# A change to a kernel

A Trainium2 kernel in raw Bass. Each change is traced through the code before it is run; then its result is given, and at the end why.

## The inputs

From the reference program:

~~~python
kernel_name = 'mk_cond_seq_d2_seqx_r8_6b625c'
~~~

The reference program's inputs, by name, type and shape:

~~~text
x: float32 [16, 128, 144]
cond_1152: float32 [16, 144]
L0_cond_Wq: float32 [144, 144]
L0_cond_Wk: float32 [144, 144]
L0_cond_Wv: float32 [144, 144]
L0_cond_Wp: float32 [144, 144]
L0_cond_bp: float32 [144]
L0_cond_W1: float32 [144, 576]
L0_cond_b1: float32 [576]
L0_cond_W2: float32 [576, 144]
L0_cond_b2: float32 [144]
L0_cond_Wa: float32 [144, 864]
L0_cond_ba: float32 [864]
L1_cond_W_qkv: float32 [144, 432]
L1_cond_b_qkv: float32 [432]
L1_cond_W_proj: float32 [144, 144]
L1_cond_b_proj: float32 [144]
L1_cond_W_fc1: float32 [144, 576]
L1_cond_b_fc1: float32 [576]
L1_cond_W_fc2: float32 [576, 144]
L1_cond_b_fc2: float32 [144]
L1_cond_W_ada: float32 [144, 864]
L1_cond_b_ada: float32 [864]
~~~

## The kernel

This version passes the check below. Parts that the changes do not touch are left out, as marked.

~~~python
from contextlib import ExitStack
import concourse.bass as bass
from concourse import mybir
F32 = mybir.dt.float32
F16 = mybir.dt.float16
BF16 = mybir.dt.bfloat16
ALU = mybir.AluOpType
ACT = mybir.ActivationFunctionType
AX_X = mybir.AxisListType.X
B, T, D = 16, 128, 144
H = 16
HD = D // H
FF = 4 * D
EPS = 1e-6
PAIRS = B // 4
TOK = 2 * T
NJ, NG = 4, 4
SLOT = 128 // NJ
PARTS = 3 * HD
MROW = PARTS
MS = 64.0
UNITS = 2 * NJ
NPROB = 4
CH = 4
KR = 109
CAT = CH * KR
QK, VC = 2 * NG * 128, D
WCOLS = QK + VC + FF
WS = 16.0
HALF = D // 2
FCH = (FF + 127) // 128
FLAST = FF - 128 * (FCH - 1)
MOD = 6 * D
MREP = 96
WAY = ([("norm_stats", 0, 0.0), ("norm_rows", 0, 2.0), ("norm_parts", 0, 3.0), ("turn_h", 0, 4.2), ("v", 0, 6.0)]
# ... lines 36 to 43 left out
       + [("turn_h", 1, 35.7)] + [("hidden", i, 37.5 + i) for i in range(3)]
       + [("mlp_out", 0, 41.0)])
SPAN = 45.0
LAG = 22.5
def first_row(stream, pair):
    return 2 * (PAIRS * stream + pair)
def at(pair, per_pair, k):
    return pair * per_pair + k
def wait(eng, sem, value):
    if not (isinstance(value, int) and value <= 0):
        eng.wait_ge(sem, value)
def two_layer_kernel(nc, x, c_rep, w_cat, w_proj, w_fc2, w_ada, wmask, qkmask, batch_sel, out):
    ctx = ExitStack()
    with ctx:
        def sb(name, shape, dt):
            return ctx.enter_context(nc.sbuf_tensor(name, shape, dt))
        def sem(name):
            return ctx.enter_context(nc.semaphore(name))
        def per_layer(make, name):
            return [make(f"{name}{l}") for l in range(2)]
        ident = sb("ident", [128, 128], F32)
        ident16 = sb("ident16", [128, 128], F16)
        identb = sb("identb", [128, 128], BF16)
        causal = sb("causal", [128, NG, 128], BF16)
        sel = sb("sel", [MREP, B, 128], BF16)
        selc = sb("selc", [MREP, B], F32)
        wmask_sb = sb("wmask_sb", [KR, CH], F32)
        qkmask_sb = sb("qkmask_sb", [128, 2], F32)
        c_sb = sb("c_sb", [HALF + 1, 2, MREP], F32)
        sc_sb = sb("sc_sb", [HALF + 1, 2, MREP], F32)
        w_raw = sb("w_raw", [KR, CH, WCOLS], F32)
        w_t = sb("w_t", [KR, WCOLS], F16)
        w16 = [sb(f"w16_{l}", [KR, CH, WCOLS], F16) for l in range(2)]
        wp_sb = [sb(f"wp_sb{l}", [HALF + 1, 2, D], F32) for l in range(2)]
        w2_sb = [sb(f"w2_sb{l}", [128, FCH, D], F32) for l in range(2)]
        wa_sb = [sb(f"wa_sb{l}", [HALF + 1, 2, MOD], F32) for l in range(2)]
        mod_f = [sb(f"mod_f{l}", [MREP, MOD], F32) for l in range(2)]
        mod_r = sb("mod_r", [MREP, MOD], F32)
        mod_b = [sb(f"mod_b{l}", [MREP, MOD], BF16) for l in range(2)]
        x_in = [sb(f"x_in{l}", [128, 2, D], F32) for l in range(2)]
        x_mid = [sb(f"x_mid{l}", [128, 2, D], F32) for l in range(2)]
        x_next = [sb(f"x_next{l}", [128, 2, D], F32) for l in range(2)]
        x_fin = [sb(f"x_fin{l}", [128, 2, D], F32) for l in range(2)]
# ... lines 87 to 99 left out
        qkT = [sb(f"qkT{l}", [128, 2 * NG, TOK], F16) for l in range(2)]
# ... lines 101 to 108 left out
        ffT = [sb(f"ffT{l}", [128, FCH, TOK], F32) for l in range(2)]
        ps = [ctx.enter_context(nc.psum_tensor(f"ps{l}", [128, 4, 512], F32)) for l in range(2)]
        const_in, sel_in, c_in = sem("const_in"), sem("sel_in"), sem("c_in")
        wraw_in = per_layer(sem, "wraw_in")
        wa_in, wp_in = per_layer(sem, "wa_in"), per_layer(sem, "wp_in")
        zeroed, ident_ok, consts_ok, ones_ok = sem("zeroed"), sem("ident_ok"), sem("consts_ok"), sem("ones_ok")
        sel_ok, silu_ok = sem("sel_ok"), sem("silu_ok")
        w_lo = per_layer(sem, "w_lo")
        w_ok = per_layer(sem, "w_ok")
        ada_ps, ada_sb = per_layer(sem, "ada_ps"), per_layer(sem, "ada_sb")
        ada_one, ada_split = per_layer(sem, "ada_one"), per_layer(sem, "ada_split")
        mod_ok = per_layer(sem, "mod_ok")
        x_loaded, y_stored = per_layer(sem, "x_loaded"), per_layer(sem, "y_stored")
        mod_ps = per_layer(sem, "mod_ps")
        st_done = per_layer(sem, "st_done")
        aggr_begun = per_layer(sem, "aggr_begun")
# ... lines 125 to 154 left out
        xmid_ok = per_layer(sem, "xmid_ok")
# ... lines 156 to 158 left out
        block = ctx.enter_context(nc.Block())
        lead = [(t + l * SPAN, 0, l, name, k) for l in range(2) for name, k, t in WAY]
        follow = [(t + LAG, 1, l, name, k) for t, _, l, name, k in lead]
        within = sorted(lead + [e for e in follow if e[0] < 2 * SPAN])
        over = sorted((t - 2 * SPAN, st, l, name, k) for t, st, l, name, k in follow if t >= 2 * SPAN)
        def turns(eng, step):
            for _, st, l, name, k in within:
                step(name, k, l, st, 0, l)
            with eng.Fori(1, PAIRS) as i:
                for t, st, l, name, k in sorted(within + [(t, 2, l, name, k) for t, _, l, name, k in over]):
                    if st == 2:
                        step(name, k, l, 1, i - 1, 2 * (i - 1) + l)
                    else:
                        step(name, k, l, st, i, 2 * i + l)
            for _, st, l, name, k in over:
                step(name, k, l, st, PAIRS - 1, 2 * (PAIRS - 1) + l)
        @block.sync
        def _(sp):
            sp.dma_start(c_sb[:, :, :], c_rep).then_inc(c_in, 16)
            sp.dma_start(wmask_sb[:, :], wmask).then_inc(const_in, 16)
            sp.dma_start(qkmask_sb[:, :], qkmask).then_inc(const_in, 16)
            sp.dma_start(selc[:, :], batch_sel).then_inc(sel_in, 16)
            for st in range(2):
                sp.sem_inc(y_stored[st], 16)
            for l in range(2):
                sp.dma_start(wa_sb[l][:, :, :], w_ada[l]).then_inc(wa_in[l], 16)
                if l == 1:
                    sp.wait_ge(w_ok[0], CH)
                sp.dma_start(w_raw[:, :, :], w_cat[l]).then_inc(wraw_in[l], 16)
                sp.dma_start(wp_sb[l][:, :, :], w_proj[l]).then_inc(wp_in[l], 16)
                sp.dma_start(w2_sb[l][:, :, :], w_fc2[l]).then_inc(wp_in[l], 16)
            def step(stage, k, layer, st, it, turn):
                if stage == "maxima":
                    b = k
                    sp.wait_ge(mT_sb[st], at(turn, 2, b + 1))
                    sp.dma_start(qkT[st][MROW:128:SLOT, 0:NG, b * T:(b + 1) * T],
                                 mrow[st][b][:, :, :]).then_inc(m_moved[st][b], 16)
                if stage == "mlp_out" and layer == 1:
                    sp.wait_ge(xout_ok[st], at(turn, 1, 1))
                    sp.dma_start(out[bass.ds(first_row(st, it), 2), :, :].rearrange("b t d -> t b d"),
                                 x_fin[st][:, :, :]).then_inc(y_stored[st], 16)
            turns(sp, step)
            for st in range(2):
                sp.wait_ge(y_stored[st], at(PAIRS, 16, 16))
        @block.gpsimd
        def _(pool):
            nc.gpsimd.memset(ident[:, :], 0.0).then_inc(zeroed, 1)
            nc.gpsimd.memset(causal[:, :, :], 0.0).then_inc(zeroed, 1)
            nc.gpsimd.memset(minus_half[:, :], -0.5).then_inc(zeroed, 1)
            nc.gpsimd.memset(eps_sb[:, :], EPS).then_inc(zeroed, 1)
            pool.wait_ge(zeroed, 4)
            nc.gpsimd.affine_select(out=ident[:, :], in_=ident[:, :], compare_op=ALU.not_equal, fill=1.0,
                                    base=0, pattern=[[-1, 128]], channel_multiplier=1).then_inc(ident_ok, 1)
            nc.gpsimd.affine_select(out=causal[:, :, :], in_=causal[:, :, :], compare_op=ALU.is_ge, fill=-1e30,
                                    base=0, pattern=[[0, NG], [-1, 128]], channel_multiplier=1).then_inc(ident_ok, 1)
            def step(stage, k, layer, st, it, turn):
                if stage == "norm_stats" and k == 0 and layer == 0:
                    wait(pool, xmid_ok[st], at(turn, 1, -1))
                    pool.dma_start(x_in[st][:, :, :],
                                   x[bass.ds(first_row(st, it), 2), :, :].rearrange("b t d -> t b d")
                                   ).then_inc(x_loaded[st], 16)
                if stage == "norm_stats":
                    n = k
                    pool.wait_ge(mv_done[st], at(turn, 4, 2 * n + 2))
                    nc.gpsimd.tensor_tensor(veps[st][:, :], mv[st][:, :, 1], eps_sb[:, :], ALU.add).then_inc(veps_done[st], 1)
                    pool.wait_ge(veps_done[st], at(turn, 2, n + 1))
                    nc.gpsimd.tensor_tensor(rstd[st][:, :], veps[st][:, :], minus_half[:, :], ALU.pow).then_inc(rstd_done[st], 1)
                if stage == "weight" and layer == 0:
                    pool.wait_ge(exp_ok[st], at(turn, UNITS, k + 1))
                    pool.sem_inc(cut_begun[st], 1)
                    p = probs[st][:, k % NPROB, :, :]
                    nc.gpsimd.affine_select(out=p, in_=p, compare_op=ALU.is_ge, fill=0.0, base=0,
                                            pattern=[[0, NG], [1, 128]],
                                            channel_multiplier=-1).then_inc(cut_ok[st], 1)
            turns(pool, step)
        @block.scalar
        def _(act):
            act.wait_ge(c_in, 16)
            act.wait_ge(ones_ok, 1)
            nc.scalar.activation(sc_sb[0:HALF, :, :], c_sb[0:HALF, :, :], ACT.Silu).then_inc(silu_ok, 1)
            act.wait_ge(ident_ok, 2)
            nc.scalar.copy(ident16[:, :], ident[:, :]).then_inc(consts_ok, 1)
            nc.scalar.copy(identb[:, :], ident[:, :]).then_inc(consts_ok, 1)
            act.wait_ge(const_in, 32)
            for l in range(2):
                act.wait_ge(ada_ps[l], 1)
                nc.scalar.copy(mod_f[l][:, :].rearrange("p (a n) -> p a n", a=2),
                               ps[l][0:MREP, 0:2, 0:MOD // 2]).then_inc(ada_sb[l], 1)
                act.wait_ge(wraw_in[l], 16)
                for k in range(CH):
                    if CH * l + k > 0:
                        act.wait_ge(w_ok[(CH * l + k - 1) // CH], (CH * l + k - 1) % CH + 1)
                    nc.scalar.activation(w_t[:, :], w_raw[:, k, :], ACT.Copy,
                                         scale=wmask_sb[:, k:k + 1]).then_inc(w_lo[l], 1)
            def step(stage, k, layer, st, it, turn):
                if stage == "turn_h":
                    n = k
                    bank = 2 if n == 0 else 0
                    act.wait_ge(hT_ps[st], at(turn, 2, n + 1))
                    if n == 0:
                        wait(act, f_ps[st], at(turn, 3, 0))
# ... lines 260 to 302 left out
                if stage == "hidden":
# ... lines 304 to 309 left out
                    else:
                        o = ffT[st][0:FLAST, FCH - 1, :]
                        i = ps[st][0:FLAST, 3, 0:TOK]
                    nc.scalar.activation(o, i, func, scale=1.0 / WS).then_inc(f_sb[st], 1)
            turns(act, step)
        @block.vector
        def _(dve):
            nc.vector.memset(sc_sb[:, :, :], 1.0).then_inc(ones_ok, 1)
            for l in range(2):
                nc.vector.memset(h_cat[l][:, :, 3 * D:CAT], 1.0).then_inc(ones_ok, 1)
                nc.vector.memset(v_aug[l][:, :, :, HD], 1.0).then_inc(ones_ok, 1)
                nc.vector.memset(o_nat[l][:, :, :, HALF], 1.0).then_inc(ones_ok, 1)
                nc.vector.memset(ffT[l][64:128, FCH - 1, :], 1.0).then_inc(ones_ok, 1)
            dve.wait_ge(sel_in, 16)
            nc.vector.tensor_copy(sel[:, :, :], selc[:, :].unsqueeze(2).broadcast_to([MREP, B, 128])).then_inc(sel_ok, 1)
            dve.wait_ge(const_in, 32)
            def modulation(l):
                f, r, p = mod_f[l], mod_r, mod_b[l]
                if l == 1:
                    dve.wait_ge(mod_ok[0], 1)
                dve.wait_ge(ada_sb[l], 1)
                scales = f[:, :].rearrange("p (a s n) -> p a s n", a=2, s=3)[:, :, 1, :]
                nc.vector.tensor_scalar(scales, scales, 1.0, None, ALU.add).then_inc(ada_one[l], 1)
                dve.wait_ge(ada_one[l], 1)
                nc.vector.tensor_copy(p[:, :], f[:, :]).then_inc(ada_split[l], 1)
                dve.wait_ge(ada_split[l], 1)
                for q in (32, 64):
                    nc.vector.tensor_tensor(r[q:q + 32, :], f[q:q + 32, :], p[q:q + 32, :],
                                            ALU.subtract).then_inc(ada_split[l], 1)
                dve.wait_ge(ada_split[l], 3)
                for q in (32, 64):
                    nc.vector.tensor_copy(p[q:q + 32, :], r[q:q + 32, :]).then_inc(ada_split[l], 1)
                dve.wait_ge(ada_split[l], 5)
                nc.vector.tensor_tensor(f[64:96, :], r[64:96, :], p[64:96, :],
                                        ALU.subtract).then_inc(ada_split[l], 1)
                dve.wait_ge(ada_split[l], 6)
                nc.vector.tensor_copy(p[64:96, :], f[64:96, :]).then_inc(mod_ok[l], 1)
            for l in range(2):
                modulation(l)
                for k in range(CH):
                    dve.wait_ge(w_lo[l], k + 1)
                    nc.vector.scalar_tensor_tensor(out=w16[l][:, k, :], in0=w_raw[:, k, :], scalar=WS,
                                                   in1=w_t[:, :], op0=ALU.mult, op1=ALU.subtract).then_inc(w_ok[l], 1)
            def norm_stats(st, turn, n, x_sb, mod_at):
                for b in range(2):
                    nc.vector.bn_stats(out=stats[st][:, b, :], in_=x_sb[:, b, :]).then_inc(st_done[st], 1)
                dve.wait_ge(st_done[st], at(turn, 4, 2 * n + 2))
                dve.sem_inc(aggr_begun[st], 1)
                for b in range(2):
                    nc.vector.bn_aggr(out=mv[st][:, b, :], in_=stats[st][:, b, :]).then_inc(mv_done[st], 1)
                dve.wait_ge(mv_done[st], at(turn, 4, 2 * n + 2))
                dve.wait_ge(mod_ps[st], at(turn, 2, n + 1))
                for b in range(2):
                    nc.vector.scalar_tensor_tensor(out=ln_t[st][:, b, :], in0=x_sb[:, b, :], scalar=mv[st][:, b, 0:1],
                                                   in1=mod_at(b)[:, D:2 * D], op0=ALU.subtract,
                                                   op1=ALU.mult).then_inc(t_done[st], 1)
# ... lines 366 to 380 left out
            def residual(st, turn, n, x_sb, x_out, done):
                nc.vector.tensor_copy(gated[st][:, :, :],
                                      ps[st][:, 1, 0:2 * D].rearrange("p (b d) -> p b d", b=2)).then_inc(gated_ok[st], 1)
                dve.wait_ge(gated_ok[st], at(turn, 4, 2 * n + 1))
                nc.vector.tensor_tensor(gated[st][:, :, :], ps[st][:, 0, 0:2 * D].rearrange("p (b d) -> p b d", b=2),
                                        gated[st][:, :, :], ALU.mult).then_inc(gated_ok[st], 1)
                dve.wait_ge(gated_ok[st], at(turn, 4, 2 * n + 2))
                nc.vector.tensor_tensor(x_out[:, :, :], x_sb[:, :, :], gated[st][:, :, :], ALU.add).then_inc(done, 1)
            def step(stage, k, layer, st, it, turn):
                x_sb = ((x_in, x_next)[layer], x_mid)[k % 2][st]
                first = 2 * k
                if stage == "norm_stats":
                    if k == 1:
                        dve.wait_ge(xmid_ok[st], at(turn, 1, 1))
                    elif layer == 0:
                        dve.wait_ge(x_loaded[st], at(it, 16, 16))
                    else:
                        dve.wait_ge(xout_ok[st], at(turn, 1, 0))
                    norm_stats(st, turn, k, x_sb, lambda b: ps[st][:, first + b, :])
                if stage == "norm_rows":
                    norm_rows(st, turn, k, lambda b: ps[st][:, first + b, :])
                if stage == "norm_parts":
                    norm_parts(st, turn, k)
                if stage == "qk":
                    dve.wait_ge(qk_hi[st], at(turn, 4, k + 1))
                    wait(dve, st_ps[st], at(turn, UNITS, 0))
                    nc.vector.scalar_tensor_tensor(
                        out=qkT[st][:, 2 * k:2 * k + 2, :].rearrange("p g t -> p (g t)"),
                        in0=ps[st][:, k, :], scalar=1.0 / WS, in1=qk_lo[st][:, k, :],
                        op0=ALU.mult, op1=ALU.subtract).then_inc(qk_ok[st], 1)
                if stage == "score":
                    b, j = k // NJ, k % NJ
                    dve.wait_ge(s_ps[st], at(turn, UNITS, k + 1))
                    nc.vector.tensor_reduce(mx[st][:, b, j, :], ps[st][:, k % 4, :].rearrange("p (g k) -> p g k", g=NG),
                                            AX_X, ALU.max).then_inc(mx_ok[st], 1)
                    if j == NJ - 1:
                        dve.wait_ge(mx_ok[st], at(turn, UNITS, k + 1))
                        wait(dve, mT_ps[st], at(turn, 2, 0))
                        nc.vector.tensor_scalar(mneg[st][:, b, :, :], mx[st][:, b, :, :].rearrange("p j g -> p g j"),
                                                -1.0 / MS, None, ALU.mult).then_inc(mneg_ok[st], 1)
                if stage == "by_query":
                    b = k
                    dve.wait_ge(on_ps[st], at(turn, 2, b + 1))
                    heads = ps[st][:, 3 - b, :].rearrange("p (h s) -> p h s", h=H)
                    nc.vector.reciprocal(out=rden[st][:, b, :], in_=heads[:, :, HD]).then_inc(rden_ok[st], 1)
                    dve.wait_ge(rden_ok[st], at(turn, 2, b + 1))
                    wait(dve, onT_ps[st], at(turn, 2, 0))
                    for c in range(2):
                        hs = slice(c * H // 2, (c + 1) * H // 2)
                        nc.vector.tensor_tensor(
                            o_nat[st][:, b, c, 0:HALF].rearrange("p (h d) -> p h d", d=HD), heads[:, hs, 0:HD],
                            rden[st][:, b, hs].unsqueeze(2).broadcast_to([128, H // 2, HD]),
                            ALU.mult).then_inc(on_ok[st], 1)
                if stage == "project":
                    dve.wait_ge(pj_ps[st], at(turn, 1, 1))
                    residual(st, turn, 0, (x_in, x_next)[layer][st], x_mid[st], xmid_ok[st])
                if stage == "mlp_out":
                    dve.wait_ge(y_ps[st], at(turn, 1, 1))
                    if layer == 0:
                        residual(st, turn, 1, x_mid[st], x_next[st], xout_ok[st])
                    else:
                        dve.wait_ge(y_stored[st], at(it, 16, 16))
                        residual(st, turn, 1, x_mid[st], x_fin[st], xout_ok[st])
            turns(dve, step)
        @block.tensor
        def _(pe):
            pe.wait_ge(silu_ok, 1)
            for l in range(2):
                pe.wait_ge(wa_in[l], 16)
                for n in range(2):
                    for c in range(2):
                        last = nc.tensor.matmul(ps[l][0:MREP, n, 0:MOD // 2], sc_sb[:, c, :],
                                                wa_sb[l][:, c, n * MOD // 2:(n + 1) * MOD // 2],
                                                start=(c == 0), stop=(c == 1))
                last.then_inc(ada_ps[l], 1)
            pe.wait_ge(sel_ok, 1)
            pe.wait_ge(consts_ok, 2)
            pe.wait_ge(ones_ok, 9)
            def modulation(layer, st, it, at_b, cols):
                for b in range(2):
                    n = cols.stop - cols.start
                    last = nc.tensor.matmul(at_b(b), sel[:, bass.ds(first_row(st, it) + b, 1), :].rearrange("p a t -> p (a t)"),
                                            mod_b[layer][:, cols], start=True, stop=True)
                return last
            def transpose_h(st, bank):
                dst = ps[st][0:KR, bank, :].bitcast(F16).rearrange("p (c t) -> p c t", c=CH)
                for b in range(2):
                    for c in range(CH):
                        last = nc.tensor.transpose(dst[:, c, b * T:(b + 1) * T],
                                                   h_cat[st][:, b, c * KR:(c + 1) * KR], ident16[:, :])
                return last
            def stacked(out, layer, st, cols):
                for c in range(CH):
                    last = nc.tensor.matmul(out, w16[layer][:, c, cols], hT[st][:, c, :], start=(c == 0), stop=(c == CH - 1))
                return last
# ... lines 476 to 491 left out
            def scores_by_key(st, u):
                b, r = u // NJ, SLOT * (u % NJ)
                ts = slice(b * T, (b + 1) * T)
                for g in range(NG):
                    last = nc.tensor.matmul(ps[st][:, u % 2, g * 128:(g + 1) * 128],
                                            qkT[st][r:r + PARTS + 1, NG + g, ts], qkT[st][r:r + PARTS + 1, g, ts],
                                            start=True, stop=True, skip_group_check=True)
                last.then_inc(st_ps[st], 1)
            def values(st, u):
                b, j = u // NJ, u % NJ
                for g in range(NG):
                    last = nc.tensor.matmul(ps[st][SLOT * j:SLOT * j + HD + 1, 2, g * 128:(g + 1) * 128],
                                            v_aug[st][:, b, NJ * g + j, :], probs[st][:, u % NPROB, g, :],
                                            start=True, stop=True, skip_group_check=True)
                last.then_inc(av_ps[st], 1)
# ... lines 507 to 520 left out
            def step(stage, k, layer, st, it, turn):
# ... lines 522 to 525 left out
                if stage == "turn_h":
                    pe.wait_ge(hcat_ok[st], at(turn, 2, k + 1))
                    transpose_h(st, 2 if k == 0 else 0).then_inc(hT_ps[st], 1)
                if stage == "v":
                    pe.wait_ge(hT_sb[st], at(turn, 2, 1))
                    pe.wait_ge(w_ok[layer], CH)
                    for b in range(2):
                        for c in range(CH):
                            last = nc.tensor.matmul(ps[st][:, 3, b * D:(b + 1) * D], hT[st][:, c, b * T:(b + 1) * T],
                                                    w16[layer][:, c, QK:QK + D], start=(c == 0), stop=(c == CH - 1))
                    last.then_inc(v_ps[st], 1)
                if stage == "qk":
                    if k == 3:
# ... lines 539 to 574 left out
                if stage == "project":
# ... lines 576 to 585 left out
                    modulation(layer, st, it, lambda b: ps[st][:, 2 + b, 0:2 * D],
                               slice(3 * D, 5 * D)).then_inc(mod_ps[st], 1)
                if stage == "hidden":
                    if k == 0:
                        pe.wait_ge(hT_sb[st], at(turn, 2, 2))
                    for m in range(2 * k, min(2 * k + 2, FCH)):
                        rows = 128 if m < FCH - 1 else FLAST
                        w0 = QK + D + 128 * m
                        last = stacked(ps[st][0:rows, 1 + k, (m % 2) * TOK:(m % 2 + 1) * TOK], layer, st,
                                       slice(w0, w0 + rows))
                    last.then_inc(f_ps[st], 1)
                if stage == "mlp_out":
                    pe.wait_ge(f_sb[st], at(turn, 3, 1))
                    modulation(layer, st, it, lambda b: ps[st][:, 1, b * D:(b + 1) * D], slice(5 * D, 6 * D))
                    pe.wait_ge(f_sb[st], at(turn, 3, 3))
                    for b in range(2):
                        for m in range(FCH):
                            rows = 128 if m < FCH - 1 else FLAST + 1
                            last = nc.tensor.matmul(ps[st][:, 0, b * D:(b + 1) * D], ffT[st][0:rows, m, b * T:(b + 1) * T],
                                                    w2_sb[layer][0:rows, m, :], start=(m == 0), stop=(m == FCH - 1))
                    last.then_inc(y_ps[st], 1)
            turns(pe, step)
def _layout(inputs):
    import numpy as np
    f = {k: np.asarray(v) for k, v in inputs.items()}
    def slots(w, third):
        w = w.reshape(-1, NG, NJ, HD)
        o = np.zeros((w.shape[0], NG, NJ, SLOT), w.dtype)
        for p in range(3):
            o[..., p * HD:(p + 1) * HD] = w
        o[..., MROW] = third
        return o.reshape(w.shape[0], -1)
    def cat(wq, wk, wv, w1, bq, bk, bv, b1):
        w = np.concatenate([slots(wq, 0), slots(wk, 0), wv, w1], axis=1)
        hi = np.concatenate([slots(bq[None], 0), slots(bk[None], MS), bv[None], b1[None]], axis=1)
        lo = np.concatenate([slots(bq[None], 0), slots(bk[None], MS), bv[None], b1[None]], axis=1)
        rows = np.concatenate([w, w, w, hi, lo, np.zeros((CAT - 3 * D - 2, WCOLS), w.dtype)], axis=0)
        return np.ascontiguousarray(rows.reshape(CH, KR, WCOLS).transpose(1, 0, 2))
    def halves(w, bias):
        o = np.zeros((HALF + 1, 2, w.shape[1]), w.dtype)
        o[:HALF] = w.reshape(2, HALF, -1).transpose(1, 0, 2)
        o[HALF, 0] = bias
        return o
    def hidden(w, bias):
        o = np.zeros((FCH * 128, w.shape[1]), w.dtype)
        o[:FF] = w
        o[FF] = bias
        return np.ascontiguousarray(o.reshape(FCH, 128, -1).transpose(1, 0, 2))
    z = np.zeros(D, np.float32)
    wq, wk, wv = np.split(f["L1_cond_W_qkv"], 3, axis=1)
    bq, bk, bv = np.split(f["L1_cond_b_qkv"], 3)
    a = {"x": f["x"]}
    a["w_cat0"] = cat(f["L0_cond_Wq"], f["L0_cond_Wk"], f["L0_cond_Wv"], f["L0_cond_W1"], z, z, z, f["L0_cond_b1"])
    a["w_cat1"] = cat(wq, wk, wv, f["L1_cond_W_fc1"], bq, bk, bv, f["L1_cond_b_fc1"])
    a["w_proj0"] = halves(f["L0_cond_Wp"], f["L0_cond_bp"])
    a["w_proj1"] = halves(f["L1_cond_W_proj"], f["L1_cond_b_proj"])
    a["w_fc2_0"] = hidden(f["L0_cond_W2"], f["L0_cond_b2"])
    a["w_fc2_1"] = hidden(f["L1_cond_W_fc2"], f["L1_cond_b_fc2"])
    a["w_ada0"] = halves(f["L0_cond_Wa"], f["L0_cond_ba"])
    a["w_ada1"] = halves(f["L1_cond_W_ada"], f["L1_cond_b_ada"])
    c = f["cond_1152"]
    c_rep = np.zeros((HALF + 1, 2, MREP), c.dtype)
    for p in range(3):
        c_rep[:HALF, :, 32 * p:32 * p + B] = c.T.reshape(2, HALF, B).transpose(1, 0, 2)
    a["c_rep"] = c_rep
    r = np.arange(CAT).reshape(CH, KR).T
    low = ((r >= D) & (r < 2 * D)) | (r == 3 * D + 1)
    a["wmask"] = np.ascontiguousarray(np.where(low, WS, 0.0).astype(np.float32))
    slot = np.arange(128) % SLOT
    q_low = (slot >= 2 * HD) & (slot < 3 * HD)
    k_low = (slot >= HD) & (slot < 2 * HD)
    a["qkmask"] = np.stack([np.where(q_low, 1 / WS, 0.0), np.where(k_low, 1 / WS, 0.0)], axis=1).astype(np.float32)
    a["batch_sel"] = (np.arange(MREP)[:, None] % 32 == np.arange(B)[None]).astype(np.float32)
    return a
def kernel(**inputs):
    import concourse.bacc as bacc
    import numpy as np
    from concourse.bass_utils import run_bass_kernel_spmd
    nc = bacc.Bacc("TRN2", target_bir_lowering=False, num_devices=1)
    arrays = _layout(inputs)
    ap = {n: nc.dram_tensor(n + "_dram", a.shape, mybir.dt.from_np(a.dtype), kind="ExternalInput").ap()
          for n, a in arrays.items()}
    out = nc.dram_tensor("out_dram", (B, T, D), F32, kind="ExternalOutput").ap()
    two_layer_kernel(nc, ap["x"], ap["c_rep"], [ap["w_cat0"], ap["w_cat1"]], [ap["w_proj0"], ap["w_proj1"]],
                     [ap["w_fc2_0"], ap["w_fc2_1"]], [ap["w_ada0"], ap["w_ada1"]], ap["wmask"], ap["qkmask"],
                     ap["batch_sel"], out)
    r = run_bass_kernel_spmd(nc, [{n + "_dram": a for n, a in arrays.items()}], core_ids=[0])
    return np.asarray(r.results[0]["out_dram"])
~~~

## The check

Each version is built for the chip and then run in the instruction-level simulator with its race detector on. The run must end, and the outputs must be finite and agree with the reference within bounds. A version can fail by a data race, a semaphore race, a deadlock, NaN or inf, wrong values, a read of memory that it has not written, or a refusal by the build. The simulator fills memory that was never written with NaN and refuses most reads of bytes that still belong to an earlier tile. The race detector takes semaphore waits and drains, with what follows from them, as order. Queue order serves between TensorE's matmuls and transposes, except in the row-tile case below; on another engine it does not order a compute instruction's write after an earlier compute instruction's read, whatever the distance. It also counts as data races, when nothing orders them, two engines on one PSUM bank and 32-partition quadrant, reads included; two matmuls from different row tiles of one tiling mode into one bank and quadrant; and two Pool instructions in which different Q7 cores both read or both write the same 16 partitions, the cores being counted from each operand's start partition. A wait on an engine's compute instruction covers its earlier compute instructions. Most reads of SBUF or PSUM bytes last written under another tensor's name are refused, padding included.

## Change 1, to the kernel above

~~~diff
--- before.py
+++ after.py
@@ -24,8 +24,10 @@
 CH = 4
 KR = 109
 CAT = CH * KR
-QK, VC = 2 * NG * 128, D
-WCOLS = QK + VC + FF
+QK = 2 * NG * 128
+WCOLS = QK + D + FF
+RAWCOLS = 3 * D + FF
+BIAS_ROW = (3 * D) % KR
 WS = 16.0
 HALF = D // 2
 FCH = (FF + 127) // 128
@@ -44,6 +46,8 @@
        + [("turn_h", 1, 35.7)] + [("hidden", i, 37.5 + i) for i in range(3)]
        + [("mlp_out", 0, 41.0)])
 SPAN = 45.0
+FIRST = ([("weights", 4 + i, 12.0 + 2.5 * i) for i in range(4)] + [("ada", 1, 8.0)]
+         + [("weights", 8 + i, 23.0 + 2.0 * i) for i in range(8)])
 LAG = 22.5
 def first_row(stream, pair):
     return 2 * (PAIRS * stream + pair)
@@ -52,7 +56,7 @@
 def wait(eng, sem, value):
     if not (isinstance(value, int) and value <= 0):
         eng.wait_ge(sem, value)
-def two_layer_kernel(nc, x, c_rep, w_cat, w_proj, w_fc2, w_ada, wmask, qkmask, batch_sel, out):
+def two_layer_kernel(nc, x, c_rep, w_cat, w_proj, w_fc2, w_ada, wmask, qkmask, batch_sel, k_const, out):
     ctx = ExitStack()
     with ctx:
         def sb(name, shape, dt):
@@ -65,22 +69,21 @@
         ident16 = sb("ident16", [128, 128], F16)
         identb = sb("identb", [128, 128], BF16)
         causal = sb("causal", [128, NG, 128], BF16)
-        sel = sb("sel", [MREP, B, 128], BF16)
+        sel = sb("sel", [MREP, B, 128], F16)
         selc = sb("selc", [MREP, B], F32)
         wmask_sb = sb("wmask_sb", [KR, CH], F32)
         qkmask_sb = sb("qkmask_sb", [128, 2], F32)
         c_sb = sb("c_sb", [HALF + 1, 2, MREP], F32)
         sc_sb = sb("sc_sb", [HALF + 1, 2, MREP], F32)
-        w_raw = sb("w_raw", [KR, CH, WCOLS], F32)
-        w_t = sb("w_t", [KR, WCOLS], F16)
+        w_raw = [sb(f"w_raw{l}", [KR, CH, RAWCOLS], F32) for l in range(2)]
+        w_t = sb("w_t", [KR, 2, FF], F16)
+        x_all = sb("x_all", [128, B, D], F32)
         w16 = [sb(f"w16_{l}", [KR, CH, WCOLS], F16) for l in range(2)]
         wp_sb = [sb(f"wp_sb{l}", [HALF + 1, 2, D], F32) for l in range(2)]
         w2_sb = [sb(f"w2_sb{l}", [128, FCH, D], F32) for l in range(2)]
         wa_sb = [sb(f"wa_sb{l}", [HALF + 1, 2, MOD], F32) for l in range(2)]
         mod_f = [sb(f"mod_f{l}", [MREP, MOD], F32) for l in range(2)]
-        mod_r = sb("mod_r", [MREP, MOD], F32)
-        mod_b = [sb(f"mod_b{l}", [MREP, MOD], BF16) for l in range(2)]
-        x_in = [sb(f"x_in{l}", [128, 2, D], F32) for l in range(2)]
+        mod_b = [sb(f"mod_b{l}", [MREP, MOD], F16) for l in range(2)]
         x_mid = [sb(f"x_mid{l}", [128, 2, D], F32) for l in range(2)]
         x_next = [sb(f"x_next{l}", [128, 2, D], F32) for l in range(2)]
         x_fin = [sb(f"x_fin{l}", [128, 2, D], F32) for l in range(2)]
@@ -109,16 +112,18 @@
         ffT = [sb(f"ffT{l}", [128, FCH, TOK], F32) for l in range(2)]
         ps = [ctx.enter_context(nc.psum_tensor(f"ps{l}", [128, 4, 512], F32)) for l in range(2)]
         const_in, sel_in, c_in = sem("const_in"), sem("sel_in"), sem("c_in")
-        wraw_in = per_layer(sem, "wraw_in")
+        wraw_in = [[sem(f"wraw_in{l}{p}") for p in range(2)] for l in range(2)]
+        kconst_in, spare_ok = sem("kconst_in"), sem("spare_ok")
+        x_in = [sem(f"x_in{n}") for n in range(2)]
         wa_in, wp_in = per_layer(sem, "wa_in"), per_layer(sem, "wp_in")
         zeroed, ident_ok, consts_ok, ones_ok = sem("zeroed"), sem("ident_ok"), sem("consts_ok"), sem("ones_ok")
         sel_ok, silu_ok = sem("sel_ok"), sem("silu_ok")
-        w_lo = per_layer(sem, "w_lo")
-        w_ok = per_layer(sem, "w_ok")
+        w_lo = sem("w_lo")
+        w_ok = sem("w_ok")
         ada_ps, ada_sb = per_layer(sem, "ada_ps"), per_layer(sem, "ada_sb")
         ada_one, ada_split = per_layer(sem, "ada_one"), per_layer(sem, "ada_split")
         mod_ok = per_layer(sem, "mod_ok")
-        x_loaded, y_stored = per_layer(sem, "x_loaded"), per_layer(sem, "y_stored")
+        y_stored = per_layer(sem, "y_stored")
         mod_ps = per_layer(sem, "mod_ps")
         st_done = per_layer(sem, "st_done")
         aggr_begun = per_layer(sem, "aggr_begun")
@@ -161,9 +166,12 @@
         follow = [(t + LAG, 1, l, name, k) for t, _, l, name, k in lead]
         within = sorted(lead + [e for e in follow if e[0] < 2 * SPAN])
         over = sorted((t - 2 * SPAN, st, l, name, k) for t, st, l, name, k in follow if t >= 2 * SPAN)
-        def turns(eng, step):
-            for _, st, l, name, k in within:
-                step(name, k, l, st, 0, l)
+        def turns(eng, step, first=lambda name, k: None):
+            for _, st, l, name, k in sorted(within + [(t, 2, 0, name, k) for name, k, t in FIRST]):
+                if st == 2:
+                    first(name, k)
+                else:
+                    step(name, k, l, st, 0, l)
             with eng.Fori(1, PAIRS) as i:
                 for t, st, l, name, k in sorted(within + [(t, 2, l, name, k) for t, _, l, name, k in over]):
                     if st == 2:
@@ -174,19 +182,29 @@
                 step(name, k, l, st, PAIRS - 1, 2 * (PAIRS - 1) + l)
         @block.sync
         def _(sp):
+            for st in range(2):
+                sp.sem_inc(y_stored[st], 16)
             sp.dma_start(c_sb[:, :, :], c_rep).then_inc(c_in, 16)
+            sp.dma_start(wa_sb[0][:, :, :], w_ada[0]).then_inc(wa_in[0], 16)
+            sp.dma_start(selc[:, :], batch_sel).then_inc(sel_in, 16)
             sp.dma_start(wmask_sb[:, :], wmask).then_inc(const_in, 16)
             sp.dma_start(qkmask_sb[:, :], qkmask).then_inc(const_in, 16)
-            sp.dma_start(selc[:, :], batch_sel).then_inc(sel_in, 16)
-            for st in range(2):
-                sp.sem_inc(y_stored[st], 16)
+            sp.dma_start(w_raw[0][:, :, 0:3 * D], w_cat[0][:, :, 0:3 * D]).then_inc(wraw_in[0][0], 16)
+            sp.dma_start(x_all[:, 0:2, :], x[0:2, :, :].rearrange("b t d -> t b d")).then_inc(x_in[0], 16)
+            sp.wait_ge(spare_ok, 2)
             for l in range(2):
-                sp.dma_start(wa_sb[l][:, :, :], w_ada[l]).then_inc(wa_in[l], 16)
-                if l == 1:
-                    sp.wait_ge(w_ok[0], CH)
-                sp.dma_start(w_raw[:, :, :], w_cat[l]).then_inc(wraw_in[l], 16)
-                sp.dma_start(wp_sb[l][:, :, :], w_proj[l]).then_inc(wp_in[l], 16)
-                sp.dma_start(w2_sb[l][:, :, :], w_fc2[l]).then_inc(wp_in[l], 16)
+                slots = w16[l][BIAS_ROW:BIAS_ROW + 1, CH - 1, QK // 2:QK].rearrange("p (h s) -> p h s", s=SLOT)
+                sp.dma_start(slots[:, :, MROW:MROW + 1], k_const,
+                             allow_slow_non_contiguous=True).then_inc(kconst_in, 16)
+            sp.dma_start(w_raw[0][:, :, 3 * D:RAWCOLS], w_cat[0][:, :, 3 * D:RAWCOLS]).then_inc(wraw_in[0][1], 16)
+            sp.dma_start(x_all[:, 2:B, :], x[2:B, :, :].rearrange("b t d -> t b d")).then_inc(x_in[1], 16)
+            sp.dma_start(wa_sb[1][:, :, :], w_ada[1]).then_inc(wa_in[1], 16)
+            sp.dma_start(wp_sb[0][:, :, :], w_proj[0]).then_inc(wp_in[0], 16)
+            sp.dma_start(w2_sb[0][:, :, :], w_fc2[0]).then_inc(wp_in[0], 16)
+            sp.dma_start(w_raw[1][:, :, 0:3 * D], w_cat[1][:, :, 0:3 * D]).then_inc(wraw_in[1][0], 16)
+            sp.dma_start(w_raw[1][:, :, 3 * D:RAWCOLS], w_cat[1][:, :, 3 * D:RAWCOLS]).then_inc(wraw_in[1][1], 16)
+            sp.dma_start(wp_sb[1][:, :, :], w_proj[1]).then_inc(wp_in[1], 16)
+            sp.dma_start(w2_sb[1][:, :, :], w_fc2[1]).then_inc(wp_in[1], 16)
             def step(stage, k, layer, st, it, turn):
                 if stage == "maxima":
                     b = k
@@ -206,17 +224,15 @@
             nc.gpsimd.memset(causal[:, :, :], 0.0).then_inc(zeroed, 1)
             nc.gpsimd.memset(minus_half[:, :], -0.5).then_inc(zeroed, 1)
             nc.gpsimd.memset(eps_sb[:, :], EPS).then_inc(zeroed, 1)
+            for l in range(2):
+                spare = w16[l][:, :, 0:QK].rearrange("p c (h s) -> p c h s", s=SLOT)[:, :, :, PARTS:SLOT]
+                nc.gpsimd.memset(spare, 0.0).then_inc(spare_ok, 1)
             pool.wait_ge(zeroed, 4)
             nc.gpsimd.affine_select(out=ident[:, :], in_=ident[:, :], compare_op=ALU.not_equal, fill=1.0,
                                     base=0, pattern=[[-1, 128]], channel_multiplier=1).then_inc(ident_ok, 1)
             nc.gpsimd.affine_select(out=causal[:, :, :], in_=causal[:, :, :], compare_op=ALU.is_ge, fill=-1e30,
                                     base=0, pattern=[[0, NG], [-1, 128]], channel_multiplier=1).then_inc(ident_ok, 1)
             def step(stage, k, layer, st, it, turn):
-                if stage == "norm_stats" and k == 0 and layer == 0:
-                    wait(pool, xmid_ok[st], at(turn, 1, -1))
-                    pool.dma_start(x_in[st][:, :, :],
-                                   x[bass.ds(first_row(st, it), 2), :, :].rearrange("b t d -> t b d")
-                                   ).then_inc(x_loaded[st], 16)
                 if stage == "norm_stats":
                     n = k
                     pool.wait_ge(mv_done[st], at(turn, 4, 2 * n + 2))
@@ -240,16 +256,21 @@
             nc.scalar.copy(ident16[:, :], ident[:, :]).then_inc(consts_ok, 1)
             nc.scalar.copy(identb[:, :], ident[:, :]).then_inc(consts_ok, 1)
             act.wait_ge(const_in, 32)
-            for l in range(2):
-                act.wait_ge(ada_ps[l], 1)
-                nc.scalar.copy(mod_f[l][:, :].rearrange("p (a n) -> p a n", a=2),
-                               ps[l][0:MREP, 0:2, 0:MOD // 2]).then_inc(ada_sb[l], 1)
-                act.wait_ge(wraw_in[l], 16)
-                for k in range(CH):
-                    if CH * l + k > 0:
-                        act.wait_ge(w_ok[(CH * l + k - 1) // CH], (CH * l + k - 1) % CH + 1)
-                    nc.scalar.activation(w_t[:, :], w_raw[:, k, :], ACT.Copy,
-                                         scale=wmask_sb[:, k:k + 1]).then_inc(w_lo[l], 1)
+            def first(name, k):
+                if name == "ada":
+                    act.wait_ge(ada_ps[k], 1)
+                    nc.scalar.copy(mod_f[k][:, :].rearrange("p (a n) -> p a n", a=2),
+                                   ps[k][0:MREP, 0:2, 0:MOD // 2]).then_inc(ada_sb[k], 1)
+                else:
+                    l, part, c = k // 8, k // 4 % 2, k % 4
+                    cols = slice(0, 3 * D) if part == 0 else slice(3 * D, RAWCOLS)
+                    act.wait_ge(wraw_in[l][part], 16)
+                    wait(act, w_ok, k - 1)
+                    nc.scalar.activation(w_t[:, k % 2, 0:cols.stop - cols.start], w_raw[l][:, c, cols], ACT.Copy,
+                                         scale=wmask_sb[:, c:c + 1]).then_inc(w_lo, 1)
+            for k in range(4):
+                first("weights", k)
+            first("ada", 0)
             def step(stage, k, layer, st, it, turn):
                 if stage == "turn_h":
                     n = k
@@ -311,7 +332,7 @@
                         o = ffT[st][0:FLAST, FCH - 1, :]
                         i = ps[st][0:FLAST, 3, 0:TOK]
                     nc.scalar.activation(o, i, func, scale=1.0 / WS).then_inc(f_sb[st], 1)
-            turns(act, step)
+            turns(act, step, first)
         @block.vector
         def _(dve):
             nc.vector.memset(sc_sb[:, :, :], 1.0).then_inc(ones_ok, 1)
@@ -323,33 +344,35 @@
             dve.wait_ge(sel_in, 16)
             nc.vector.tensor_copy(sel[:, :, :], selc[:, :].unsqueeze(2).broadcast_to([MREP, B, 128])).then_inc(sel_ok, 1)
             dve.wait_ge(const_in, 32)
-            def modulation(l):
-                f, r, p = mod_f[l], mod_r, mod_b[l]
-                if l == 1:
-                    dve.wait_ge(mod_ok[0], 1)
-                dve.wait_ge(ada_sb[l], 1)
-                scales = f[:, :].rearrange("p (a s n) -> p a s n", a=2, s=3)[:, :, 1, :]
-                nc.vector.tensor_scalar(scales, scales, 1.0, None, ALU.add).then_inc(ada_one[l], 1)
-                dve.wait_ge(ada_one[l], 1)
-                nc.vector.tensor_copy(p[:, :], f[:, :]).then_inc(ada_split[l], 1)
-                dve.wait_ge(ada_split[l], 1)
-                for q in (32, 64):
-                    nc.vector.tensor_tensor(r[q:q + 32, :], f[q:q + 32, :], p[q:q + 32, :],
-                                            ALU.subtract).then_inc(ada_split[l], 1)
-                dve.wait_ge(ada_split[l], 3)
-                for q in (32, 64):
-                    nc.vector.tensor_copy(p[q:q + 32, :], r[q:q + 32, :]).then_inc(ada_split[l], 1)
-                dve.wait_ge(ada_split[l], 5)
-                nc.vector.tensor_tensor(f[64:96, :], r[64:96, :], p[64:96, :],
-                                        ALU.subtract).then_inc(ada_split[l], 1)
-                dve.wait_ge(ada_split[l], 6)
-                nc.vector.tensor_copy(p[64:96, :], f[64:96, :]).then_inc(mod_ok[l], 1)
-            for l in range(2):
-                modulation(l)
-                for k in range(CH):
-                    dve.wait_ge(w_lo[l], k + 1)
-                    nc.vector.scalar_tensor_tensor(out=w16[l][:, k, :], in0=w_raw[:, k, :], scalar=WS,
-                                                   in1=w_t[:, :], op0=ALU.mult, op1=ALU.subtract).then_inc(w_ok[l], 1)
+            def first(name, k):
+                if name == "ada":
+                    f, p = mod_f[k], mod_b[k]
+                    dve.wait_ge(ada_sb[k], 1)
+                    scales = f[:, :].rearrange("p (a s n) -> p a s n", a=2, s=3)[:, :, 1, :]
+                    nc.vector.tensor_scalar(scales, scales, 1.0, None, ALU.add).then_inc(ada_one[k], 1)
+                    dve.wait_ge(ada_one[k], 1)
+                    nc.vector.tensor_copy(p[:, :], f[:, :]).then_inc(ada_split[k], 1)
+                    dve.wait_ge(ada_split[k], 1)
+                    nc.vector.tensor_tensor(p[32:64, :], f[32:64, :], p[32:64, :], ALU.subtract).then_inc(mod_ok[k], 1)
+                else:
+                    l, part, c = k // 8, k // 4 % 2, k % 4
+                    dve.wait_ge(w_lo, k + 1)
+                    t, raw = w_t[:, k % 2, :], w_raw[l][:, c, :]
+                    def parts(out, cols, of=lambda a: a):
+                        return nc.vector.scalar_tensor_tensor(
+                            out=out, in0=of(raw[:, cols]), scalar=WS,
+                            in1=of(t[:, cols] if part == 0 else t[:, 0:FF]), op0=ALU.mult, op1=ALU.subtract)
+                    if part == 0:
+                        slots = w16[l][:, c, 0:QK].rearrange("p (h s) -> p h s", s=SLOT)
+                        for r in range(3):
+                            parts(slots[:, :, r * HD:(r + 1) * HD], slice(0, 2 * D),
+                                  lambda a: a.rearrange("p (h d) -> p h d", d=HD))
+                        parts(w16[l][:, c, QK:QK + D], slice(2 * D, 3 * D)).then_inc(w_ok, 1)
+                    else:
+                        parts(w16[l][:, c, QK + D:WCOLS], slice(3 * D, RAWCOLS)).then_inc(w_ok, 1)
+            for k in range(4):
+                first("weights", k)
+            first("ada", 0)
             def norm_stats(st, turn, n, x_sb, mod_at):
                 for b in range(2):
                     nc.vector.bn_stats(out=stats[st][:, b, :], in_=x_sb[:, b, :]).then_inc(st_done[st], 1)
@@ -387,13 +410,16 @@
                 dve.wait_ge(gated_ok[st], at(turn, 4, 2 * n + 2))
                 nc.vector.tensor_tensor(x_out[:, :, :], x_sb[:, :, :], gated[st][:, :, :], ALU.add).then_inc(done, 1)
             def step(stage, k, layer, st, it, turn):
-                x_sb = ((x_in, x_next)[layer], x_mid)[k % 2][st]
+                b0 = first_row(st, it)
+                x_lay = x_next[st] if layer == 1 else x_all[:, bass.ds(b0, 2), :]
+                x_sb = x_mid[st] if k == 1 else x_lay
                 first = 2 * k
                 if stage == "norm_stats":
                     if k == 1:
                         dve.wait_ge(xmid_ok[st], at(turn, 1, 1))
                     elif layer == 0:
-                        dve.wait_ge(x_loaded[st], at(it, 16, 16))
+                        early = st == 0 and isinstance(it, int) and it == 0
+                        dve.wait_ge(x_in[0 if early else 1], 16)
                     else:
                         dve.wait_ge(xout_ok[st], at(turn, 1, 0))
                     norm_stats(st, turn, k, x_sb, lambda b: ps[st][:, first + b, :])
@@ -433,7 +459,7 @@
                             ALU.mult).then_inc(on_ok[st], 1)
                 if stage == "project":
                     dve.wait_ge(pj_ps[st], at(turn, 1, 1))
-                    residual(st, turn, 0, (x_in, x_next)[layer][st], x_mid[st], xmid_ok[st])
+                    residual(st, turn, 0, x_lay, x_mid[st], xmid_ok[st])
                 if stage == "mlp_out":
                     dve.wait_ge(y_ps[st], at(turn, 1, 1))
                     if layer == 0:
@@ -441,18 +467,20 @@
                     else:
                         dve.wait_ge(y_stored[st], at(it, 16, 16))
                         residual(st, turn, 1, x_mid[st], x_fin[st], xout_ok[st])
-            turns(dve, step)
+            turns(dve, step, first)
         @block.tensor
         def _(pe):
-            pe.wait_ge(silu_ok, 1)
-            for l in range(2):
-                pe.wait_ge(wa_in[l], 16)
-                for n in range(2):
-                    for c in range(2):
-                        last = nc.tensor.matmul(ps[l][0:MREP, n, 0:MOD // 2], sc_sb[:, c, :],
-                                                wa_sb[l][:, c, n * MOD // 2:(n + 1) * MOD // 2],
-                                                start=(c == 0), stop=(c == 1))
-                last.then_inc(ada_ps[l], 1)
+            def first(name, k):
+                if name == "ada":
+                    pe.wait_ge(silu_ok, 1)
+                    pe.wait_ge(wa_in[k], 16)
+                    for n in range(2):
+                        for c in range(2):
+                            last = nc.tensor.matmul(ps[k][0:MREP, n, 0:MOD // 2], sc_sb[:, c, :],
+                                                    wa_sb[k][:, c, n * MOD // 2:(n + 1) * MOD // 2],
+                                                    start=(c == 0), stop=(c == 1))
+                    last.then_inc(ada_ps[k], 1)
+            first("ada", 0)
             pe.wait_ge(sel_ok, 1)
             pe.wait_ge(consts_ok, 2)
             pe.wait_ge(ones_ok, 9)
@@ -528,7 +556,8 @@
                     transpose_h(st, 2 if k == 0 else 0).then_inc(hT_ps[st], 1)
                 if stage == "v":
                     pe.wait_ge(hT_sb[st], at(turn, 2, 1))
-                    pe.wait_ge(w_ok[layer], CH)
+                    pe.wait_ge(kconst_in, 32)
+                    pe.wait_ge(w_ok, 8 * layer + 4)
                     for b in range(2):
                         for c in range(CH):
                             last = nc.tensor.matmul(ps[st][:, 3, b * D:(b + 1) * D], hT[st][:, c, b * T:(b + 1) * T],
@@ -588,6 +617,7 @@
                 if stage == "hidden":
                     if k == 0:
                         pe.wait_ge(hT_sb[st], at(turn, 2, 2))
+                        pe.wait_ge(w_ok, 8 * layer + 8)
                     for m in range(2 * k, min(2 * k + 2, FCH)):
                         rows = 128 if m < FCH - 1 else FLAST
                         w0 = QK + D + 128 * m
@@ -604,23 +634,13 @@
                             last = nc.tensor.matmul(ps[st][:, 0, b * D:(b + 1) * D], ffT[st][0:rows, m, b * T:(b + 1) * T],
                                                     w2_sb[layer][0:rows, m, :], start=(m == 0), stop=(m == FCH - 1))
                     last.then_inc(y_ps[st], 1)
-            turns(pe, step)
+            turns(pe, step, first)
 def _layout(inputs):
     import numpy as np
     f = {k: np.asarray(v) for k, v in inputs.items()}
-    def slots(w, third):
-        w = w.reshape(-1, NG, NJ, HD)
-        o = np.zeros((w.shape[0], NG, NJ, SLOT), w.dtype)
-        for p in range(3):
-            o[..., p * HD:(p + 1) * HD] = w
-        o[..., MROW] = third
-        return o.reshape(w.shape[0], -1)
-    def cat(wq, wk, wv, w1, bq, bk, bv, b1):
-        w = np.concatenate([slots(wq, 0), slots(wk, 0), wv, w1], axis=1)
-        hi = np.concatenate([slots(bq[None], 0), slots(bk[None], MS), bv[None], b1[None]], axis=1)
-        lo = np.concatenate([slots(bq[None], 0), slots(bk[None], MS), bv[None], b1[None]], axis=1)
-        rows = np.concatenate([w, w, w, hi, lo, np.zeros((CAT - 3 * D - 2, WCOLS), w.dtype)], axis=0)
-        return np.ascontiguousarray(rows.reshape(CH, KR, WCOLS).transpose(1, 0, 2))
+    def cat(w, bias):
+        rows = np.concatenate([w, w, w, bias[None], bias[None], np.zeros((CAT - 3 * D - 2, RAWCOLS), w.dtype)], axis=0)
+        return np.ascontiguousarray(rows.reshape(CH, KR, RAWCOLS).transpose(1, 0, 2))
     def halves(w, bias):
         o = np.zeros((HALF + 1, 2, w.shape[1]), w.dtype)
         o[:HALF] = w.reshape(2, HALF, -1).transpose(1, 0, 2)
@@ -631,12 +651,11 @@
         o[:FF] = w
         o[FF] = bias
         return np.ascontiguousarray(o.reshape(FCH, 128, -1).transpose(1, 0, 2))
-    z = np.zeros(D, np.float32)
-    wq, wk, wv = np.split(f["L1_cond_W_qkv"], 3, axis=1)
-    bq, bk, bv = np.split(f["L1_cond_b_qkv"], 3)
     a = {"x": f["x"]}
-    a["w_cat0"] = cat(f["L0_cond_Wq"], f["L0_cond_Wk"], f["L0_cond_Wv"], f["L0_cond_W1"], z, z, z, f["L0_cond_b1"])
-    a["w_cat1"] = cat(wq, wk, wv, f["L1_cond_W_fc1"], bq, bk, bv, f["L1_cond_b_fc1"])
+    w = np.concatenate([f["L0_cond_Wq"], f["L0_cond_Wk"], f["L0_cond_Wv"], f["L0_cond_W1"]], axis=1)
+    a["w_cat0"] = cat(w, np.concatenate([np.zeros(3 * D, w.dtype), f["L0_cond_b1"]]))
+    a["w_cat1"] = cat(np.concatenate([f["L1_cond_W_qkv"], f["L1_cond_W_fc1"]], axis=1),
+                      np.concatenate([f["L1_cond_b_qkv"], f["L1_cond_b_fc1"]]))
     a["w_proj0"] = halves(f["L0_cond_Wp"], f["L0_cond_bp"])
     a["w_proj1"] = halves(f["L1_cond_W_proj"], f["L1_cond_b_proj"])
     a["w_fc2_0"] = hidden(f["L0_cond_W2"], f["L0_cond_b2"])
@@ -645,7 +664,7 @@
     a["w_ada1"] = halves(f["L1_cond_W_ada"], f["L1_cond_b_ada"])
     c = f["cond_1152"]
     c_rep = np.zeros((HALF + 1, 2, MREP), c.dtype)
-    for p in range(3):
+    for p in range(2):
         c_rep[:HALF, :, 32 * p:32 * p + B] = c.T.reshape(2, HALF, B).transpose(1, 0, 2)
     a["c_rep"] = c_rep
     r = np.arange(CAT).reshape(CH, KR).T
@@ -655,7 +674,9 @@
     q_low = (slot >= 2 * HD) & (slot < 3 * HD)
     k_low = (slot >= HD) & (slot < 2 * HD)
     a["qkmask"] = np.stack([np.where(q_low, 1 / WS, 0.0), np.where(k_low, 1 / WS, 0.0)], axis=1).astype(np.float32)
-    a["batch_sel"] = (np.arange(MREP)[:, None] % 32 == np.arange(B)[None]).astype(np.float32)
+    a["batch_sel"] = ((np.arange(MREP)[:, None] % 32 == np.arange(B)[None])
+                      & (np.arange(MREP)[:, None] < 64)).astype(np.float32)
+    a["k_const"] = np.full((1, H, 1), MS * WS, np.float16)
     return a
 def kernel(**inputs):
     import concourse.bacc as bacc
@@ -668,6 +689,6 @@
     out = nc.dram_tensor("out_dram", (B, T, D), F32, kind="ExternalOutput").ap()
     two_layer_kernel(nc, ap["x"], ap["c_rep"], [ap["w_cat0"], ap["w_cat1"]], [ap["w_proj0"], ap["w_proj1"]],
                      [ap["w_fc2_0"], ap["w_fc2_1"]], [ap["w_ada0"], ap["w_ada1"]], ap["wmask"], ap["qkmask"],
-                     ap["batch_sel"], out)
+                     ap["batch_sel"], ap["k_const"], out)
     r = run_bass_kernel_spmd(nc, [{n + "_dram": a for n, a in arrays.items()}], core_ids=[0])
     return np.asarray(r.results[0]["out_dram"])
~~~

### Trace

1. Hunks in order.
- Constants: `RAWCOLS` = 1008, `BIAS_ROW` = 432 % 109 = 105, `WCOLS` stays 1744.
- `FIRST`: weights 4..7 at 12 to 19.5, ada 1 at 8.0, weights 8..15 at 23 to 37.
- Signature gains `k_const`.
- Buffers: `sel` and `mod_b` become F16; `w_raw` per layer; `w_t` has two slots; `x_all` is new; `mod_r` and `x_in` tiles go.
- Semaphores: `wraw_in[l][p]`, `kconst_in`, `spare_ok`, `x_in[n]`, single `w_lo` and `w_ok`.
- `turns` merges `FIRST` into the first trip.
- SP: new DMA order, `k_const` into `w16`, split weight and x loads.
- Pool: memset of the spare columns of `w16`; x DMA removed.
- ACT, DVE, PE: `first` for weights and ada; ada 1 uses `ps[1]` banks 0, 1.
- DVE step reads `x_all`; PE waits on `kconst_in`, `w_ok`.
- Layout: compact `w_cat`, two-part `c_rep` and `batch_sel`, `k_const`.

2. SBUF per partition. Removed: `w_raw` 27904, `w_t` 3488, `mod_r` 3456, `x_in` 2304, total 37152. Added: `w_raw` 2 × 16128 = 32256, `w_t` 2304, `x_all` 9216, total 43776. Growth is 6624 bytes. Lines 87 to 108 are partly left out, so the total cannot be formed.

3. The `w_t` slots. ACT step k writes slot `k % 2` after `wait(act, w_ok, k - 1)`. For k = 0 and 1 the value is at most 0 and the slots are fresh. For k = 2, `w_ok` ≥ 1 means DVE step 0 is done, the last reader of slot 0. For k = 9, `w_ok` ≥ 8 covers step 7, slot 1. For k = 15, `w_ok` ≥ 14 covers step 13. The increment sits on the last of the four DVE instructions of a part-0 step, and that covers the earlier three. DVE waits `w_lo` ≥ k + 1. DVE reads `t[:, 0:288]` and `t[:, 288:432]` in part 0 and `t[:, 0:576]` in part 1, each inside what ACT wrote in that step. The slot reuse is ordered both ways.

4. Who writes `w16`? Per slot of 32 columns, DVE writes 0:27 in three pieces of 9 (288 columns = 32 heads × 9, matching 1024 / 32 = 32 slots). Pool writes 27:32 on partitions 0:109, all four chunks. The DMA overwrites column 27 of the 16 key slots at partition 105, chunk 3, after `sp.wait_ge(spare_ok, 2)`. PE waits `kconst_in` ≥ 32, which needs both DMAs complete and carries the Pool memsets with it. The value 64 × 16 = 1024 equals what the old path gave in row 432. The old low row 433 gave 1024 − 1024 = 0, and it now holds the memset's 0. Every byte has a writer and the values agree.

5. Pool neighbours. The two spare memsets write different tensors from start partition 0, as the memsets of `ident` and `causal` before them do, so each Q7 core keeps its own 16 partitions. The `affine_select` pair follows `pool.wait_ge(zeroed, 4)` and touches no `w16` byte. The removed x DMA took `wait(pool, xmid_ok[st], ...)` with it, which guarded only the `x_in` tile that no longer exists.

6. `w_ok` on PE against the schedule. "v" of layer 0 at 6.0 needs 4, met in the prologue. "hidden" at 37.5 needs 8, from weights 7 at 19.5. Layer 1 "v" at 51 needs 12, from weights 11 at 29. Layer 1 "hidden" needs 16, from weights 15 at 37. Each producer stands earlier in the common time order, so no cycle forms. The "qk" matmuls follow "v" on the PE queue.

7. The `x_all` reads. Stream 0, trip 0 reads rows 0:2 after `x_in[0]` ≥ 16. Stream 1, trip 0 reads rows 8:10 after `x_in[1]`. In the `Fori` trips `it` is not an int, so `x_in[1]` is waited on; the last trip reads rows 14:16 of 16. Nothing rewrites `x_all`, and "project" reads it later on the same DVE queue, behind that wait.

8. The modulation split. `p` takes the F16 copy of `f` on 96 rows, then `p[32:64]` becomes `f − p` in place after `ada_split` ≥ 1. Both inputs start at partition 32. Rows 64:96 of `sel` are zero and rows 64:96 of `p` are finite, since `c_rep` is zero there and the bias row is 1. Two F16 parts carry about 22 bits, against about 24 before. `sel` and `mod_b` are both F16, so the operand types match. The numbers look sound.

9. PSUM for ada 0. PE writes `ps[0]` banks 0, 1; ACT copies them after `ada_ps[0]` and increments `ada_sb[0]`; DVE then increments `mod_ok[0]`. The first PE step that rewrites these banks sits in lines 522 to 525, which are left out. The diff does not touch them. They are the only place where `mod_ok` can be waited on before `mod_b` is read, and `mod_ok[0]` follows the copy as before.

10. PSUM for ada 1. PE writes `ps[1][0:96, 0:2, 0:432]` at time 8.0. Stream 1 starts at 0.0 + `LAG` = 22.5, so nothing has used `ps[1]` before. ACT reads those banks after `ada_ps[1]`. At 22.5 the DVE step "norm_stats" for stream 1, k = 0, reads `ps[1][:, 0 + b, :]` after `mod_ps[1]` ≥ 1, so PE writes banks 0, 1 of `ps[1]` at that step. Is that write ordered after ACT's copy?

11. The chain. A wait on `mod_ok[0]` does not help, since `mod_ok[0]` comes from the prologue, before ada 1. Other PE waits lie between 8.0 and 22.5. ACT and DVE run their ada 1 pieces at 8.0 in queue order, and a wait on a later compute instruction of an engine covers its earlier compute instructions. The printed PE waits at `hcat_ok[0]` (4.2) and `hT_sb[0]` (6.0) are too early. The entries of `WAY` between 6.0 and 35.7 are left out; they hold "qk", "score", "maxima", "weight" and "by_query". The printed DVE code shows `qk_ok`, `mx_ok` and `mneg_ok` produced in those stages and `dve.wait_ge(ada_sb[k], 1)` at 8.0 ahead of any stage timed later. The score matmuls read `qkT`, written by DVE. Any such PE wait on a DVE or ACT instruction timed after 8.0 and before 22.5 closes the chain. The printed lines show no fault here, and the exact wait is not printed.

12. Remaining operands. The `k_const` DMA is F16 to F16 on SP, so no cast; shapes are [1, 16, 1] on both sides, 2-byte aligned, each element named once. `wp_in[l]` still takes two DMAs, 32 in all. `const_in` is still 32. `mod_b[1]` is first read near time 45, and `mod_ok[1]` comes from DVE at 8.0.

13. Weighing. No printed line shows a certain fault. The riskiest new access is ACT's read of `ps[1]` banks 0, 1 in ada 1 against stream 1's first matmul there; `dve.wait_ge(ada_sb[k], 1)` followed by PE's waits on later DVE work should close it. A race there is the likeliest failure, then a build refusal over the single-element DMA or space. The forecast is a pass.

Verdict before the run: it passes the check (chance of passing: 62 in 100).

### Result

The version failed with a data race.

~~~text
RaceCondition: Single-core race (core 0)
WRITE(w16_0) without proper synchronization with prior op WRITE(w16_0) that updates kconst_in to 16, but this WRITE only waited on kconst_in >= 0. The prior op is SDMA packets on HWDGE queue of SP (qSPDynamicHW) engines 0,1,2,3,4,5,6,7,8,9,10,11,12,13,14,15 (#7 on engine 0).
The two writes touch different bytes of one aligned 4-byte SBUF block, which the hardware read-modify-writes as a unit.
Prior Instruction I-62 :  SP DMACopy wait:S[spare_ok]>=2 out=[dt.float16@w16_0_set+738251:[[6976, 1], [32, 16], [1, 1]]] in=[dt.float16@k_const_dram_set:[[1, 16], [1, 1], [1, 1]]] queue=qSPDynamicHW mode=Copy oob_is_err=True cce_op=AluOpType.bypass single_packet=False ant_dge_precooked=False  update:S[kconst_in]+=16
Current Instruction I-1188 : DVE TensorScalarPtr out=[dt.float16@w16_0_set+5250:[[6976, 109], [32, 32], [1, 9]]] in=[dt.float32@w_raw0_set+3024:[[4032, 109], [1, 288]], 16, dt.float16@w_t_set+576:[[1152, 109], [1, 288]]] op0=AluOpType.mult reverse0=False op1=AluOpType.subtract reverse1=False apply_transpose=False is_tensor_scalar_addr=False is_scalar_tensor_tensor=True is_tensor_tensor_scan=False negate_second_output=False 
~~~

## Trying a fix

The message sets SP's `k_const` DMA against a DVE write of `w16_0`. The DVE offset 5250 is 3 × 1744 + 18, so this is chunk 3, `r` = 2, columns 18 to 26 of each slot. The DMA fills column 27 of the key slots at partition 105. Columns 26 and 27 are two-byte halves of one aligned word, which step 4 treated as independent bytes. The new DMA set this off: DVE has no wait on `kconst_in`, and only PE waits for it. The Pool memset also touches column 27, but ACT's `ident_ok` wait and DVE's `w_lo` wait order it first. One repair is to order DMA and DVE. Waiting for 32 before chunk 3 serves both layers, as SP needs only Pool's `spare_ok`.

~~~diff
--- before.py
+++ after.py
@@ -364,4 +364,6 @@
                             in1=of(t[:, cols] if part == 0 else t[:, 0:FF]), op0=ALU.mult, op1=ALU.subtract)
                     if part == 0:
+                        if c == CH - 1:
+                            dve.wait_ge(kconst_in, 32)
                         slots = w16[l][:, c, 0:QK].rearrange("p (h s) -> p h s", s=SLOT)
                         for r in range(3):
~~~

The wait counts both DMAs in full before DVE writes chunk 3 of layer 0; layer 1's chunk 3 follows under the same count. The DMAs depend only on Pool's memsets, so no cycle arises, and no space is added. The remaining risk is a second fault behind the first, above all the second use of `ps[1]` by ada 1, whose order against stream 1 likely rests on left-out waits. A pass is the likelier end. Chance of passing: 84 in 100.

The patched version passed the check.

The run confirms that ordering both `k_const` DMAs before DVE's chunk 3 removes the reported race, and no second fault showed; the patched version was not run on a chip. The patch cures the fault. It gives up the overlap of those DMAs with DVE's q, k and v pieces of layer 0's chunk 3, which now also wait for layer 1's DMA. What the forecast says of `ps[1]` is a guess at left-out waits, and ada 1 is the first use of `ps[1]`, as step 10 has it, not the second.

## Why change 1 failed

The rule comes from the message: an unordered DMA write and DVE write to different bytes of one aligned 4-byte SBUF block race, because the block is read, modified and written as a unit. In the printed lines of the original kernel DVE alone wrote `w16`, whole chunks at a time, and `MROW` there was filled by the same write as its neighbours.

By the message a chip could lose either write (not run). The Trainium skill, "DMA: Bandwidth & Descriptors", says that DMA transfers under 512 bytes read-modify-write.

The trace in hindsight. Step 4 went wrong. It listed three writers of `w16` and closed with "Every byte has a writer and the values agree." It ordered the DMA after the memset and PE after the DMA, but never asked what orders the DMA against DVE. Step 12 passed the DMA as "2-byte aligned" and looked no further.

The pair could be seen in the printed code: `PARTS = 3 * HD` is odd, so DVE's last piece ends in the first half of a word, and DVE's `first` had no wait on `kconst_in`.

Step 13 was therefore wrong to say "No printed line shows a certain fault", and it named the wrong riskiest access. The ada 1 read of `ps[1]` from steps 10 and 11 stands unchanged in the patched version, where the detector reported nothing. The semaphore counts of steps 3 and 6 hold.

To carry over. When a change gives an SBUF tensor of 1- or 2-byte elements a second writer, such as a single-element DMA beside a DVE write, compute whether bytes of the two writers fall in one aligned 4-byte word. If they do, look for what orders the two writes, such as a semaphore chain.
